# A change to a kernel

A Trainium2 kernel in raw Bass. Each change is traced through the code before it is run; then its result is given, and at the end why.

## The reference

~~~python
import numpy as np
import jax
import jax.numpy as jnp
def _softmax(x, axis=-1):
    return jax.nn.softmax(x, axis=axis)
def _gelu(x):
    return jax.nn.gelu(x, approximate=True)
def _silu(x):
    return jax.nn.silu(x)
def _sigmoid(x):
    return jax.nn.sigmoid(x)
def _layernorm(x, axis=-1, eps=1e-05):
    m = jnp.mean(x, axis=axis, keepdims=True)
    v = jnp.var(x, axis=axis, keepdims=True)
    return (x - m) / jnp.sqrt(v + eps)
def _scatter_add(tgt, idx, src, axis=0):
    return tgt.at[idx].add(src)
def _segment_sum(src, seg, n):
    return jax.ops.segment_sum(src, seg, n)
kernel_name = 'mk_adj_preln_d1_adj_r2_c8da03'
def setup_inputs(seed: int=0):
    np.random.seed(seed)
    _w = jnp.asarray
    def _rec_inputs():
        import jax
        import jax.numpy as jnp
        _gk = jax.random.key(seed)
        x = -0.006082 + 1.001 * jax.random.normal(jax.random.fold_in(_gk, 1), (8192, 64), jnp.float32)
        _a = jax.random.bernoulli(jax.random.fold_in(_gk, 2), 0.000488281, (8192, 8192))
        adj = _a.astype(jnp.int32)
        return (x, adj)
    x, adj = _rec_inputs()
    def _L0_gnn_setup():
        import jax, jax.numpy as jnp
        import numpy as np
        ALPHA = 0.2
        NEG_INF = -9000000000000000.0
        key = jax.random.key(seed)
        k1, k2, k3, k4 = jax.random.split(key, 4)
        N, F_IN, F_OUT = (512, 64, 64)
        h = jax.random.normal(k1, (N, F_IN), dtype=jnp.float32)
        adj = jax.random.randint(k2, (N, N), 0, 2, dtype=jnp.int32)
        lim_W = 1.414 * np.sqrt(6.0 / (F_IN + F_OUT))
        W = jax.random.uniform(k3, (F_IN, F_OUT), minval=-lim_W, maxval=lim_W, dtype=jnp.float32)
        lim_a = 1.414 * np.sqrt(6.0 / (2 * F_OUT + 1))
        a = jax.random.uniform(k4, (2 * F_OUT, 1), minval=-lim_a, maxval=lim_a, dtype=jnp.float32)
        return {'h': h, 'adj': adj, 'W': W, 'a': a}
    _L0_gnn_all = _L0_gnn_setup()
    _L0_gnn_in = {k: v for k, v in _L0_gnn_all.items() if k in ('W', 'a')}
    del _L0_gnn_all
    return {'x': x, 'adj': adj, 'L0_gnn_W': _L0_gnn_in['W'], 'L0_gnn_a': _L0_gnn_in['a']}
def reference(x, adj, L0_gnn_W, L0_gnn_a):
    import jax
    import jax.numpy as jnp
    def _L0_gnn_ref(h, adj, W, a):
        import jax, jax.numpy as jnp
        import numpy as np
        ALPHA = 0.2
        NEG_INF = -9000000000000000.0
        F_OUT = W.shape[1]
        Wh = h @ W
        a1, a2 = (a[:F_OUT, 0], a[F_OUT:, 0])
        e = (Wh @ a1)[:, None] + (Wh @ a2)[None, :]
        e = jax.nn.leaky_relu(e, negative_slope=ALPHA)
        scores = jnp.where(adj > 0, e, jnp.float32(NEG_INF))
        attention = jax.nn.softmax(scores, axis=1)
        h_prime = attention @ Wh
        return jax.nn.elu(h_prime)
    h = jnp.maximum(_layernorm(x, axis=-1), 0.0)
    x = x + _L0_gnn_ref(h, adj, L0_gnn_W, L0_gnn_a)
    return x
_drawn_inputs = setup_inputs
def setup_inputs(seed=0):
    import zlib
    import numpy as np
    out = dict(_drawn_inputs(seed))
    spreads = {}
    factors = {}
    for name, (base, spread) in spreads.items():
        noise = np.random.default_rng([zlib.crc32(name.encode()), seed]).standard_normal(out[name].shape)
        drawn = base * np.exp(spread * noise) if base else spread * noise
        out[name] = jnp.asarray(drawn.astype(out[name].dtype))
    for name, factor in factors.items():
        out[name] = (out[name] * factor).astype(out[name].dtype)
    return out
~~~

## The kernel

This version passes the check below. Parts that the changes do not touch are left out, as marked.

~~~python
from contextlib import ExitStack
import concourse.bass as bass
from concourse import mybir
ALU = mybir.AluOpType
ACT = mybir.ActivationFunctionType
AX = mybir.AxisListType
F32 = mybir.dt.float32
BF16 = mybir.dt.bfloat16
F16 = mybir.dt.float16
F8 = mybir.dt.float8e4
I32 = mybir.dt.int32
I8 = mybir.dt.int8
U8 = mybir.dt.uint8
P = 128
ALPHA = 0.2
EPS = 1e-5
TOP = 2.0 ** 15
LEAST = 2.0 ** -14
SPLIT = 2.0 ** 11
MASKED = -4.5e16
EDGE = 0xC0
DOWN = 0x40404040
def build_gat(nc, x, adj, W, a, out, s_nodes):
    N, F = x.shape
    FE = F + 1
    FX = F + 2
    FP = 2 * FE
    JB = N // P
    HB = JB // 2
    NW = JB // 2
    UW = N // 2
    TW = UW // 2
    UT = UW // TW
    RT = 8
    RM = 4
    RC = 4
    BU = 8
    PU = BU // 2
    NU = NW * PU
    NI = NU // BU
    GU = UW // (2 * P)
    KE = 4
    NR = 4
    RR = JB // NR
    PR = RR // 2
    HP = PR // 2
    TR = 8
    assert JB % (2 * NR) == 0 and NU % BU == 0 and 2 * F == P and HP % 2 == 0 and RT == UT * PU
    ctx = ExitStack()
    with ctx:
        def sb(name, shape, dt=F32):
            return ctx.enter_context(nc.sbuf_tensor(name, shape, dt))
        def sem(name):
            return ctx.enter_context(nc.semaphore(name))
        adj_ring = sb("adj_ring", [P, RT, TW], I32)
        code = sb("code", [P, RM, UW], U8)
        work = sb("work", [P, 8, UW], U8)
        ups, codeT, sign = work[:, 0:2], work[:, 2:6], work[:, 6:8]
        trow = sb("trow", [P, N])
        Wh = sb("Wh", [P, JB, FX])
        V = sb("V", [P, JB, 2 * FP], F16)
        lows = sb("lows", [P, 2, 2, 2, FE])
        parts = sb("parts", [P, 2, 2, 2, FE])
        sums = sb("sums", [P, KE, FE])
        flat = work[:, :, :].rearrange("p r w -> p (r w)").bitcast(F32)
        xh = flat[:, 0:JB * F].rearrange("p (r f) -> p r f", f=F)
        sq = flat[:, JB * F:2 * JB * F].rearrange("p (r f) -> p r f", f=F)
        Y = flat[:, 0:4 * RR * F].rearrange("p (b h r f) -> p b h r f", b=2, h=2, f=F)
# ... lines 69 to 73 left out
        WT = sb("WT", [F, P])
# ... lines 75 to 77 left out
        eps = sb("eps", [P, 1])
        stat = lows[:, :, :, :, :].rearrange("p o k s f -> p (o k s f)")[:, 0:5 * JB].rearrange("p (n j) -> p n j", j=JB)
        ext = sb("ext", [P, 3])
        norm2 = sb("norm2", [F, 1])
# ... lines 82 to 87 left out
        ab = sb("ab", [P, JB])
# ... lines 89 to 99 left out
        psum = ctx.enter_context(nc.psum_tensor("psum", [P, 8, 512], F32))
        unitT = [psum[:, 2 * i:2 * i + 2, :].rearrange("p b w -> p (b w)") for i in range(2)]
# ... lines 102 to 113 left out
        s_nm = sem("minus_mean_ready")
        s_xc = sem("centred")
# ... lines 116 to 118 left out
        s_rstd = sem("reciprocal_ready")
        s_Wcopy = sem("W_copied")
        s_hT = sem("hT_in_psum")
        s_hTc = sem("hT_copied")
# ... lines 123 to 130 left out
        s_norm = sem("norms_of_W_step")
        s_sq2 = sem("bound_ready")
        s_u = sem("u_written")
        s_us = sem("u_scaled")
        s_yy = sem("exponents_ready")
        s_ns = sem("minus_s_ready")
        s_ab = sem("alpha_beta_ready")
        s_umin = sem("umin_ready")
        s_flag = sem("flag_ready")
        s_Y = sem("Y_ready")
        s_hi = sem("high_parts_ready")
        s_lo = sem("low_parts_ready")
        s_uhi = sem("high_parts_of_u_ready")
        s_ulo = sem("low_parts_of_u_ready")
        s_tp = sem("t_of_a_round_in_psum")
        s_trow = sem("t_of_a_round_on_all_partitions")
        s_total = sem("total_in_psum")
        s_adj = [sem(f"adj_loaded_{t}") for t in range(RT)]
        s_edge = sem("edge_codes_of_a_tile_written")
        s_sign = sem("signs_written")
        s_code = sem("codes_of_a_unit_written")
        s_T = sem("unit_transposed")
        s_codeT = sem("transposed_unit_copied")
        s_up = sem("ups_written")
        s_mult = sem("unit_multiplied")
        s_acc = [sem(f"sums_of_pair_taken_{i}") for i in range(2)]
        s_low = sem("low_parts_of_sums_copied")
        s_sum2 = sem("sums_of_block_ready")
        s_lone = sem("rows_without_an_edge_found")
        s_fix = sem("rows_without_an_edge_filled")
        s_rden = sem("denominators_inverted")
        s_hp = sem("means_ready")
        s_neg = sem("minus_negative_part_ready")
# ... lines 164 to 169 left out
        ONE = 1
        TWO = 2
# ... lines 172 to 174 left out
        def block_and_half(k):
            return k % 2, k % PU // 2
        def pair(c):
            return hT[:, c * P:(c + 1) * P]
        def out_of(r):
            return slice(r * RR, (r + 1) * RR)
        with nc.Block() as block:
            @block.sync
            def _(sp):
                xs = x.rearrange("(g p b) f -> p g b f", p=P, b=2)
                with nc.allow_non_contiguous_dma(reason="pairs of rows of x, 512 bytes each"):
                    for r in range(NR):
                        sp.dma_start(xh[:, out_of(r), :].rearrange("p (g b) f -> p g b f", b=2),
                                     xs[:, r * PR:(r + 1) * PR]).then_inc(s_x[r], 16)
                def load(w, t):
                    b, h = block_and_half(t // UT)
                    col = h * UW + t % UT * TW
                    sp.dma_start(adj_ring[:, t, :], adj_v[w, b, :, col:col + TW] if isinstance(w, int) else
                                 adj_v[bass.ds(w, 1), b, :, col:col + TW].rearrange("o p j -> p (o j)"))\
                        .then_inc(s_adj[t], 16)
                for t in range(RT):
                    load(0, t)
                with sp.Fori(1, NW) as w:
                    for t in range(RT):
                        sp.wait_ge(s_edge, w * RT + t - RT + 1)
                        load(w, t)
            @block.gpsimd
            def _(pool):
                nc.gpsimd.memset(ident[:, :], 0.0).then_inc(s_id0, 1)
                nc.gpsimd.memset(identb[:, :], 0.0).then_inc(s_id0, 1)
                nc.gpsimd.memset(ones[:, :], 1.0).then_inc(s_const, 1)
                nc.gpsimd.memset(Wx[:, :], 0.0).then_inc(s_const, 1)
                nc.gpsimd.memset(eps[:, :], EPS).then_inc(s_const, 1)
                nc.gpsimd.memset(tot[:, F:FE], float(N)).then_inc(s_const, 1)
                nc.gpsimd.memset(ext[:, 2:3], 0.0).then_inc(s_const, 1)
                pool.wait_ge(s_id0, 2)
                for m in (ident, identb):
                    nc.gpsimd.affine_select(out=m[:, :], in_=m[:, :], compare_op=ALU.not_equal, fill=1.0, base=0,
                                            pattern=[[-1, P]], channel_multiplier=1).then_inc(s_const, 1)
                pool.wait_ge(s_const, 7)
                pool.wait_ge(s_w, 48)
                nc.gpsimd.tensor_copy(Wx[0:F, 0:F], W2[0:F, :]).then_inc(s_Wcopy, 1)
                nc.gpsimd.tensor_copy(Wx[F:P, FX:FX + F], W2[F:P, :]).then_inc(s_Wcopy, 1)
                def body(i):
                    if i:
                        pool.wait_ge(s_pos, i)
                        pool.wait_ge(s_out, 16 * i)
                    pool.dma_start(xg[:, :, :].rearrange("p (w b) f -> p w b f", b=2), x_i[i]).then_inc(s_xg, 16)
                    pool.wait_ge(s_res, i + 1)
                    pool.dma_start(out_i[i], res[:, :, :].rearrange("p (w b) f -> p w b f", b=2)).then_inc(s_out, 16)
                for i in range(NI):
                    body(i)
                pool.wait_ge(s_out, 16 * NI)
            @block.scalar
            def _(act):
                act.sem_inc(s_codeT, TWO)
                for h in range(2):
                    act.dma_start(W2[h * F:(h + 1) * F, :], W).then_inc(s_w, 16)
                with nc.allow_non_contiguous_dma(reason="128 numbers"):
                    act.dma_start(a_sb[:, :], a.rearrange("(c f) o -> f (c o)", c=2)).then_inc(s_w, 16)
                def squares(b):
                    act.wait_ge(s_xc, b + 1)
                    nc.scalar.activation(sq[:, out_of(b)], xh[:, out_of(b)], ACT.Square).then_inc(s_sq, 1)
                def copy_hT(b):
                    act.wait_ge(s_hT, b + 1)
                    nc.scalar.activation(hT[:, b * PR * P:(b + 1) * PR * P].rearrange("p (b w) -> p b w", b=2),
                                         hT_ps[b % 2], ACT.Relu).then_inc(s_hTc, 1)
                def deviation(b):
                    act.wait_ge(s_var, b + 1)
                    nc.scalar.activation(stat[:, 3, out_of(b)], stat[:, 2, out_of(b)], ACT.Sqrt, bias=eps[:, :],
                                         scale=1.0 / F).then_inc(s_std, 1)
                act.wait_ge(s_wp, 1)
                nc.scalar.activation(WT[:, :], psum[0:F, 7, 0:P], ACT.Copy).then_inc(s_wt, 1)
                squares(0)
                act.wait_ge(s_wp, 2)
                act.wait_ge(s_Wcopy, 2)
                nc.scalar.activation(Wx[0:F, F:FX], psum[0:F, 7, P:P + 2], ACT.Copy).then_inc(s_wx, 1)
                nc.scalar.activation(Wx[F:P, FX + F:2 * FX], psum[F:P, 7, P:P + 2], ACT.Copy).then_inc(s_wx, 1)
                copy_hT(0)
                act.wait_ge(s_const, 7)
# ... lines 255 to 259 left out
                act.wait_ge(s_norm, 2)
                nc.scalar.activation(ext[0:F, 2:3], norm2[:, :], ACT.Sqrt, scale=float(F)).then_inc(s_sq2, 1)
                def spread(r):
                    act.wait_ge(s_tp, r + 1)
                    nc.scalar.activation(trow[:, r * TR * P:(r + 1) * TR * P].rearrange("p (g q b) -> p g b q", q=P, b=2),
                                         t_ps[r % 3].rearrange("p (g b q) -> p g b q", q=P, b=2), ACT.Copy)\
                        .then_inc(s_trow, 1)
                def high_parts(r):
                    for h in range(2):
                        act.wait_ge(s_Y, 2 * r + h + 1)
                        nc.scalar.activation(V[:, out_of(r), h * FP:h * FP + F], Y[:, r % 2, h], ACT.Copy,
                                             scale=1.0 / SPLIT).then_inc(s_hi, 1)
                spread(0)
# ... lines 273 to 279 left out
                for h in range(2):
                    nc.scalar.activation(V[:, :, h * FP + F], uu[:, 2 + h], ACT.Copy, scale=1.0 / SPLIT).then_inc(s_uhi, 1)
                def step(i, k):
                    b, h = block_and_half(k)
                    B = (i * 2 + k // PU) * 2 + b
                    nc.scalar.activation(sign[:, k % 2].bitcast(I8), trow[:, h * UW:(h + 1) * UW], ACT.Sign,
                                         bias=ns[:, B:B + 1] if isinstance(B, int) else ns[:, bass.ds(B, 1)],
                                         scale=-1.0).then_inc(s_sign, 1)
                def copy_unit(i, k):
                    act.wait_ge(s_mult, i * BU + k + 1)
                    act.wait_ge(s_T, RM + i * BU + k + 1)
                    nc.scalar.copy(codeT[:, k % RC].bitcast(I32), unitT[k % 2].bitcast(I32)).then_inc(s_codeT, 1)
                def copy_lows(i, o):
                    act.wait_ge(s_mult, RC + (i * 2 + o + 1) * PU)
                    nc.scalar.activation(lows[:, o], acc_pair[o].rearrange("p k (s l f) -> p k s l f", s=2, l=2)[:, :, :, 1],
                                         ACT.Copy, scale=1.0 / SPLIT).then_inc(s_low, 1)
                def negative_part(i):
                    act.wait_ge(s_hp, i + 1)
                    nc.scalar.activation(neg[:, :, :], hp, ACT.Relu, scale=-1.0).then_inc(s_neg, 1)
                    act.wait_ge(s_neg, i + 1)
                    nc.scalar.activation(neg[:, :, :], neg[:, :, :], ACT.Exp, scale=-1.0).then_inc(s_exp, 1)
                spread(3)
                high_parts(0)
# ... lines 303 to 313 left out
                act.wait_ge(s_yy, 2)
                nc.scalar.activation(ab[:, :], yy[:, :], ACT.Exp).then_inc(s_ab, 1)
                nc.scalar.activation(umin[:, :], lim[:, 1:2], ACT.Exp, bias=lim[:, 3:4], scale=-1.0)\
                    .then_inc(s_umin, 1)
# ... lines 318 to 320 left out
                def body(i, first=False, last=False):
                    for k in range(BU):
                        if not (last and k + 1 >= BU):
                            copy_unit(i, k + 1)
                        if k == 1 and not first:
                            copy_lows(i - 1, 1)
                        if k == 5:
                            copy_lows(i, 0)
                        if not (last and k + 3 >= BU):
                            step(i, k + 3)
                        if k == 4 and not first:
                            negative_part(i - 1)
                body(0, first=True)
                with act.Fori(1, NI - 1) as i:
                    body(i)
                body(NI - 1, last=True)
                copy_lows(NI - 1, 1)
                negative_part(NI - 1)
            @block.vector
            def _(dve):
                dve.sem_inc(s_code, TWO)
                dve.sem_inc(s_acc[0], ONE)
                def centre(b):
                    r = out_of(b)
                    dve.wait_ge(s_x[b], 16)
                    nc.vector.reduce_sum(stat[:, 0, r], xh[:, r], axis=AX.X).then_inc(s_sum, 1)
                    dve.wait_ge(s_sum, b + 1)
                    nc.vector.tensor_scalar(stat[:, 1, r], stat[:, 0, r], -1.0 / F, None, ALU.mult).then_inc(s_nm, 1)
                    dve.wait_ge(s_nm, b + 1)
                    nc.vector.tensor_tensor(xh[:, r], xh[:, r], stat[:, 1, r].unsqueeze(2).to_broadcast([P, RR, F]),
                                            ALU.add).then_inc(s_xc, 1)
                def variance(b):
                    dve.wait_ge(s_sq, b + 1)
                    nc.vector.reduce_sum(stat[:, 2, out_of(b)], sq[:, out_of(b)], axis=AX.X).then_inc(s_var, 1)
                def copy_Wh(b):
                    r = out_of(b)
                    dve.wait_ge(s_std, b + 1)
                    nc.vector.reciprocal(stat[:, 4, r], stat[:, 3, r]).then_inc(s_rstd, 1)
                    dve.wait_ge(s_rstd, b + 1)
                    for i in range(2):
                        r = slice(b * RR + i * 2 * HP, b * RR + (i + 1) * 2 * HP)
                        dve.wait_ge(s_Wh, 2 * b + i + 1)
                        nc.vector.tensor_tensor(Wh[:, r, :].rearrange("p (b j) f -> p b j f", b=2),
                                                Wh_ps[i][:, :, 0:HP * FX].rearrange("p b (j f) -> p b j f", f=FX),
                                                stat[:, 4, r].rearrange("p (b j) -> p b j", b=2).unsqueeze(3)
                                                .to_broadcast([P, 2, HP, FX]), ALU.mult).then_inc(s_Whc, 1)
                def edges(i, k):
                    dve.wait_ge(s_T, i * BU + k + 1)
                    t = k % PU * UT
                    for c in range(UT):
                        dve.wait_ge(s_adj[t + c], (i * 2 + k // PU) * 16 + 16)
                    nc.vector.tensor_scalar(code[:, k % RM, :], adj_ring[:, t:t + UT, :].rearrange("p t w -> p (t w)"), 0.0,
                                            float(EDGE), ALU.is_gt, ALU.mult).then_inc(s_edge, UT)
                def codes(i, k):
                    dve.wait_ge(s_edge, (i * BU + k + 1) * UT)
                    dve.wait_ge(s_sign, i * BU + k + 1)
                    mine = code[:, k % RM].bitcast(I32)
                    nc.vector.scalar_tensor_tensor(out=mine, in0=sign[:, k % 2].bitcast(I32), scalar=DOWN, in1=mine,
                                                   op0=ALU.bitwise_xor, op1=ALU.bitwise_and).then_inc(s_code, 1)
                def find_ups(i, k):
                    dve.wait_ge(s_codeT, TWO + i * BU + k + 1)
                    dve.wait_ge(s_mult, i * BU + k + RC - 1)
                    nc.vector.tensor_scalar(ups[:, k % 2].bitcast(I32), codeT[:, k % RC].bitcast(I32), 1, DOWN,
                                            ALU.logical_shift_right, ALU.bitwise_and).then_inc(s_up, 1)
                def take_sums(i, o):
                    w = i * 2 + o
                    dve.wait_ge(s_low, w + 1)
                    nc.vector.tensor_tensor(parts[:, o], lows[:, o], acc_pair[o].rearrange("p k (s l f) -> p k s l f", s=2, l=2)
                                            [:, :, :, 0], ALU.add).then_inc(s_acc[o], 1)
                    dve.wait_ge(s_acc[o], ONE + i + 1)
                    for k in range(2):
                        B = w * 2 + k
                        nc.vector.scalar_tensor_tensor(out=sums[:, o * 2 + k], in0=parts[:, o, k, 1],
                                                       scalar=ab[:, B:B + 1] if isinstance(B, int) else ab[:, bass.ds(B, 1)],
                                                       in1=parts[:, o, k, 0], op0=ALU.mult, op1=ALU.add).then_inc(s_sum2, 1)
                def divide(i):
                    dve.wait_ge(s_sum2, (i + 1) * KE)
                    nc.vector.scalar_tensor_tensor(out=fill[:, :, :], in0=sums[:, :, F:FE].to_broadcast([P, KE, FE]),
                                                   scalar=0.0, in1=tot[:, :].unsqueeze(1).to_broadcast([P, KE, FE]),
                                                   op0=ALU.is_equal, op1=ALU.mult).then_inc(s_lone, 1)
                    dve.wait_ge(s_lone, i + 1)
                    nc.vector.tensor_tensor(sums[:, :, :], sums[:, :, :], fill[:, :, :], ALU.add).then_inc(s_fix, 1)
                    dve.wait_ge(s_fix, i + 1)
                    nc.vector.reciprocal(rden[:, :], sums[:, :, F]).then_inc(s_rden, 1)
                    dve.wait_ge(s_rden, i + 1)
                    nc.vector.tensor_tensor(hp, sums[:, :, 0:F],
                                            rden[:, :].unsqueeze(2).to_broadcast([P, KE, F]), ALU.mult).then_inc(s_hp, 1)
                def result(i):
                    dve.wait_ge(s_xg, i * 16 + 16)
                    dve.wait_ge(s_exp, i + 1)
                    nc.vector.scalar_tensor_tensor(out=hp, in0=hp, scalar=0.0, in1=xg[:, :, :],
                                                   op0=ALU.max, op1=ALU.add).then_inc(s_pos, 1)
                    dve.wait_ge(s_pos, i + 1)
                    nc.vector.scalar_tensor_tensor(out=res[:, :, :], in0=neg[:, :, :], scalar=-1.0, in1=hp,
                                                   op0=ALU.add, op1=ALU.add).then_inc(s_res, 1)
                centre(0)
                centre(1)
                variance(0)
                centre(2)
                variance(1)
                copy_Wh(0)
                centre(3)
                variance(2)
                copy_Wh(1)
                variance(3)
                dve.wait_ge(s_wt, 1)
                nc.vector.tensor_tensor(WT2[:, :], WT[:, 0:F], WT[:, 0:F], ALU.mult).then_inc(s_norm, 1)
                dve.wait_ge(s_norm, 1)
                nc.vector.reduce_sum(norm2[:, :], WT2[:, :], axis=AX.X).then_inc(s_norm, 1)
                copy_Wh(2)
                copy_Wh(3)
                dve.wait_ge(s_Whc, 2 * NR)
                t_all = Wh[:, :, F + 1]
                nc.vector.tensor_reduce(ext[:, 0:1], t_all, AX.X, ALU.max).then_inc(s_ext, 1)
                nc.vector.tensor_reduce(ext[:, 1:2], t_all, AX.X, ALU.min).then_inc(s_ext, 1)
                dve.wait_ge(s_ext, 2)
                nc.vector.tensor_scalar(ext[:, 1:2], ext[:, 1:2], -1.0, None, ALU.mult).then_inc(s_ext, 1)
                dve.wait_ge(s_extp, 1)
                nc.vector.tensor_reduce(ext2[:, 0:1], psum[0:3, 7, 0:P], AX.X, ALU.max).then_inc(s_ext, 1)
                dve.wait_ge(s_ext, 4)
                nc.vector.tensor_scalar(extd[:, :], ident[0:3, 0:3], ext2[:, 0:1], None, ALU.mult).then_inc(s_ext, 1)
                dve.wait_ge(s_extp, 2)
                nc.vector.tensor_copy(lim[:, 0:3], psum[:, 7, P:P + 3]).then_inc(s_ext, 1)
# ... lines 444 to 446 left out
                nc.vector.tensor_scalar(lim[:, 5:6], lim[:, 2:3], 1.0, 1.0 / (TOP * SPLIT), ALU.max,
                                        ALU.mult).then_inc(s_lim, 1)
                dve.wait_ge(s_lim, 1)
                nc.vector.reciprocal(lim[:, 6:7], lim[:, 5:6]).then_inc(s_lim, 1)
                nc.vector.tensor_scalar(ns[:, :], Wh[:, :, F], -1.0, None, ALU.mult).then_inc(s_ns, 1)
                dve.wait_ge(s_u, 2)
                dve.wait_ge(s_lim, 2)
                nc.vector.tensor_scalar(uu[:, 2:4], uu[:, 0:2], lim[:, 6:7], None, ALU.mult).then_inc(s_us, 1)
                def low_parts(r):
                    for h in range(2):
                        o = h * FP
                        dve.wait_ge(s_hi, 2 * r + h + 1)
                        nc.vector.scalar_tensor_tensor(out=V[:, out_of(r), o + FE:o + FE + F],
                                                       in0=V[:, out_of(r), o:o + F], scalar=-SPLIT, in1=Y[:, r % 2, h],
                                                       op0=ALU.mult, op1=ALU.add).then_inc(s_lo, 1)
                def products(r):
                    for h in range(2):
                        if r >= 2:
                            dve.wait_ge(s_lo, 2 * (r - 2) + h + 1)
                        nc.vector.tensor_tensor(Y[:, r % 2, h], Wh[:, out_of(r), 0:F],
                                                uu[:, 2 + h, out_of(r)].unsqueeze(2).to_broadcast([P, RR, F]),
                                                ALU.mult).then_inc(s_Y, 1)
                dve.wait_ge(s_us, 1)
                products(0)
# ... lines 471 to 475 left out
                for h in range(2):
                    dve.wait_ge(s_uhi, h + 1)
                    nc.vector.scalar_tensor_tensor(out=V[:, :, h * FP + FE + F], in0=V[:, :, h * FP + F], scalar=-SPLIT,
                                                   in1=uu[:, 2 + h], op0=ALU.mult, op1=ALU.add).then_inc(s_ulo, 1)
                codes(0, 0)
                products(2)
# ... lines 482 to 484 left out
                low_parts(2)
                low_parts(3)
                s_all = Wh[:, :, F]
                nc.vector.tensor_scalar(yy[:, :], s_all, lim[:, 0:1], -(1 - ALPHA), ALU.add, ALU.mult).then_inc(s_yy, 1)
                dve.wait_ge(s_yy, 1)
                nc.vector.tensor_scalar(yy[:, :], yy[:, :], 0.0, None, ALU.min).then_inc(s_yy, 1)
                dve.wait_ge(s_total, 1)
                nc.vector.tensor_reduce(tot[:, 0:F], total_ps.rearrange("p (r f) -> p f r", f=F), AX.X, ALU.add)\
                    .then_inc(s_acc[1], ONE)
                dve.wait_ge(s_umin, 1)
                nc.vector.tensor_scalar(flag[:, :], umin[:, :], lim[:, 6:7], LEAST * SPLIT, ALU.mult, ALU.is_lt)\
                    .then_inc(s_flag, 1)
                def body(i, first=False, last=False):
                    for k in range(BU):
                        if not (last and k + 2 >= BU):
                            codes(i, k + 2)
                        find_ups(i, k)
                        if not (last and k + 3 >= BU):
                            edges(i, k + 3)
                        if k == 2 and not first:
                            take_sums(i - 1, 1)
                            divide(i - 1)
                        if k == 5 and not first:
                            result(i - 1)
                        if k == 6:
                            take_sums(i, 0)
                dve.wait_ge(s_lo, 2 * NR)
                dve.wait_ge(s_ab, 1)
                body(0, first=True)
                with dve.Fori(1, NI - 1) as i:
                    body(i)
                body(NI - 1, last=True)
                take_sums(NI - 1, 1)
                divide(NI - 1)
                result(NI - 1)
            @block.tensor
            def _(pe):
                pe.sem_inc(s_T, RM)
                pe.sem_inc(s_mult, RC)
                pe.wait_ge(s_w, 48)
                pe.wait_ge(s_const, 7)
                nc.tensor.transpose(psum[0:F, 7, 0:P], W2[:, :], ident[:, :]).then_inc(s_wp, 1)
                pe.wait_ge(s_wt, 1)
                nc.tensor.matmul(psum[:, 7, P:P + 2], WT[:, :], a_sb[:, :], start=True, stop=True).then_inc(s_wp, 1)
                def transpose_round(b):
                    pe.wait_ge(s_xc, b + 1)
                    if b >= 2:
                        pe.wait_ge(s_hTc, b - 1)
                    for c in range(PR):
                        r = 2 * (b * PR + c)
                        last = nc.tensor.transpose(hT_ps[b % 2][:, c // 4, (c % 4) * P:(c % 4 + 1) * P],
                                                   xh[:, r:r + 2, :].rearrange("p r f -> p (r f)"), ident[:, :])
                    last.then_inc(s_hT, 1)
                def Wh_half_rounds(b):
                    pe.wait_ge(s_hTc, b + 1)
                    for i in range(2):
                        if b:
                            pe.wait_ge(s_Whc, 2 * b + i - 1)
                        for c in range(HP):
                            last = nc.tensor.matmul(Wh_ps[i][:, c // (HP // 2), (c % (HP // 2)) * 2 * FX:
                                                             (c % (HP // 2) + 1) * 2 * FX],
                                                    pair(b * PR + i * HP + c), Wx[:, :], start=True, stop=True)
                        last.then_inc(s_Wh, 1)
# ... lines 548 to 553 left out
                def t_round(r):
                    if r >= 3:
                        pe.wait_ge(s_trow, r - 2)
                    for j in range(TR):
                        last = nc.tensor.transpose(t_ps[r % 3][:, j * P:(j + 1) * P],
                                                   Wh[:, r * TR + j, F + 1:FX].to_broadcast([P, P]), ident[:, :])
                    last.then_inc(s_tp, 1)
                pe.wait_ge(s_hTc, NR)
                pe.wait_ge(s_Whc, 2 * NR)
                t_round(0)
                pe.wait_ge(s_ext, 3)
# ... lines 565 to 570 left out
                    t_round(r)
                for g in range(JB // TR):
                    last = nc.tensor.matmul(total_ps.rearrange("p (r f) -> p r f", f=F), ones[:, :],
                                            Wh[:, g * TR:(g + 1) * TR, 0:F], start=g == 0, stop=g == JB // TR - 1)
                last.then_inc(s_total, 1)
                for r in range(4, JB // TR):
                    t_round(r)
                def transpose_unit(i, k):
                    pe.wait_ge(s_codeT, i * BU + k + 1)
                    pe.wait_ge(s_code, TWO + i * BU + k + 1)
                    mine = code[:, k % RM].bitcast(BF16)
                    into = unitT[k % 2].bitcast(BF16)
                    for g in range(GU):
                        last = nc.tensor.transpose(into[:, g * P:(g + 1) * P], mine[:, g * P:(g + 1) * P], identb[:, :])
                    last.then_inc(s_T, 1)
                def multiply_unit(i, k):
                    b, h = block_and_half(k)
                    o = k // PU
                    sums_of = acc[o][b]
                    if k % PU == 0:
                        pe.wait_ge(s_acc[o], ONE + i)
                    pe.wait_ge(s_up, i * BU + k + 1)
                    pe.sem_inc(s_go, 1)
                    up8, down8 = [m.bitcast(F8).rearrange("p (g q b) -> p g b q", q=P, b=2)
                                  for m in (ups[:, k % 2], codeT[:, k % RC])]
                    for j in range(HB):
                        jb = h * HB + j
                        nc.tensor.matmul(sums_of[:, 0:FP], up8[:, j // 2, j % 2], V[:, jb, 0:FP],
                                         start=h == 0 and j == 0, stop=False, skip_group_check=True)
                        last = nc.tensor.matmul(sums_of[:, FP:2 * FP], down8[:, j // 2, j % 2], V[:, jb, FP:2 * FP],
                                                start=False, stop=h == 1 and j == HB - 1, skip_group_check=True)
                    last.then_inc(s_mult, 1)
                def body(i, last=False):
                    for k in range(BU):
                        if not (last and k + 2 >= BU):
                            transpose_unit(i, k + 2)
                        multiply_unit(i, k)
                pe.wait_ge(s_trow, JB // TR)
                transpose_unit(0, 0)
                transpose_unit(0, 1)
                pe.wait_ge(s_lo, 2 * NR)
                pe.wait_ge(s_ulo, 2)
                with pe.Fori(0, NI - 1) as i:
# ... lines 614 to 616 left out
        A = ring[:, 0:N]
# ... lines 618 to 622 left out
        Q = N // NR
        DSTEPS = 9
        def probT_round(r):
            return probT[:, r * Q:(r + 1) * Q], half[r % 2]
# ... lines 627 to 640 left out
        def needed(engine):
            return engine.value_load(flag[0:1, 0:1], min_val=0, max_val=1) != 0
        def rows(what, w, b):
            return what[bass.ds(w, 1), b].rearrange("o p j -> p (o j)")
        x_b = x.rearrange("(w p b) f -> w b p f", p=P, b=2)
        out_b = out.rearrange("(w p b) f -> w b p f", p=P, b=2)
        with nc.Block() as general:
            @general.sync
            def _(sp):
                with sp.If(needed(sp)):
                    sp.sem_inc(g_out, ONE)
                    with sp.Fori(0, NW) as w:
                        for b in range(2):
                            sp.wait_ge(g_read, ONE + w * 2 + b)
                            sp.dma_start(A, rows(adj_v, w, b)).then_inc(g_adj, 16)
                            sp.wait_ge(g_res, ONE + w * 2 + b)
                            sp.dma_start(xt, rows(x_b, w, b)).then_inc(g_x, 16)
            @general.scalar
            def _(act):
                with act.If(needed(act)):
                    with act.Fori(0, NW) as w:
                        for b in range(2):
                            i = w * 2 + b
                            act.wait_ge(g_dve, i * DSTEPS + 6)
                            for r in range(NR):
                                nc.scalar.activation(score[:, r * Q:(r + 1) * Q], score[:, r * Q:(r + 1) * Q], ACT.Exp,
                                                     bias=rowmax[:, :]).then_inc(g_prob, 1)
                            for r in (1, 3):
                                act.wait_ge(g_round, i * NR + r + 1)
                                nc.scalar.activation(*probT_round(r), ACT.Copy).then_inc(g_odd, 1)
                            act.wait_ge(g_dve, i * DSTEPS + 9)
                            nc.scalar.activation(negt, negt, ACT.Exp).then_inc(g_neg, 1)
                            act.wait_ge(g_res, ONE + i + 1)
                            act.dma_start(rows(out_b, w, b), rest).then_inc(g_out, 16)
                    act.wait_ge(g_out, ONE + 16 * JB)
            @general.vector
            def _(dve):
                with dve.If(needed(dve)):
                    dve.sem_inc(g_read, ONE)
                    dve.sem_inc(g_res, ONE)
                    dve.sem_inc(g_even, ONE)
                    nc.vector.tensor_copy(Wh1[:, :, 0:F], Wh[:, :, 0:F]).then_inc(g_Wh1, 1)
                    nc.vector.memset(Wh1[:, :, F:FE], 1.0).then_inc(g_Wh1, 1)
                    with dve.Fori(0, NW) as w:
                        for b in range(2):
                            i = w * 2 + b
                            def after(k):
                                dve.wait_ge(g_dve, i * DSTEPS + k)
                            dve.wait_ge(g_adj, i * 16 + 16)
                            nc.vector.tensor_scalar(score, A, 0.0, None, ALU.is_gt).then_inc(g_read, 1)
                            dve.wait_ge(g_read, ONE + i + 1)
                            nc.vector.tensor_scalar(score, score, -1.0, -MASKED, ALU.add, ALU.mult).then_inc(g_dve, 1)
                            after(1)
                            nc.vector.tensor_tensor(score, score, trow[:, :], ALU.add).then_inc(g_dve, 1)
                            after(2)
                            nc.vector.tensor_scalar(score, score, Wh[:, bass.ds(i, 1), F], None, ALU.add)\
                                .then_inc(g_dve, 1)
                            after(3)
                            nc.vector.scalar_tensor_tensor(out=score, in0=score, scalar=ALPHA, in1=score, op0=ALU.mult,
                                                           op1=ALU.max).then_inc(g_dve, 1)
                            after(4)
                            nc.vector.tensor_reduce(rowmax[:, :], score, AX.X, ALU.max).then_inc(g_dve, 1)
                            after(5)
                            nc.vector.tensor_scalar(rowmax[:, :], rowmax[:, :], -1.0, None, ALU.mult).then_inc(g_dve, 1)
                            for r in (0, 2):
                                dve.wait_ge(g_round, i * NR + r + 1)
                                nc.vector.tensor_copy(*probT_round(r)).then_inc(g_even, 1)
                            dve.wait_ge(g_acc, i + 1)
                            nc.vector.reciprocal(rdent[:, :], acc1[:, F:FE]).then_inc(g_dve, 1)
                            after(7)
                            nc.vector.tensor_scalar(hpt, acc1[:, 0:F], rdent[:, :], None, ALU.mult).then_inc(g_dve, 1)
                            after(8)
                            nc.vector.tensor_scalar(negt, hpt, 0.0, None, ALU.min).then_inc(g_dve, 1)
                            dve.wait_ge(g_neg, i + 1)
                            nc.vector.tensor_scalar(hpt, hpt, 0.0, -1.0, ALU.max, ALU.add).then_inc(g_fin, 1)
                            dve.wait_ge(g_fin, i * 2 + 1)
                            nc.vector.tensor_tensor(hpt, hpt, negt, ALU.add).then_inc(g_fin, 1)
                            dve.wait_ge(g_fin, i * 2 + 2)
                            dve.wait_ge(g_x, i * 16 + 16)
                            dve.wait_ge(g_out, ONE + i * 16)
                            nc.vector.tensor_tensor(rest, hpt, xt, ALU.add).then_inc(g_res, 1)
            @general.tensor
            def _(pe):
                with pe.If(needed(pe)):
                    pe.wait_ge(g_Wh1, 2)
                    with pe.Fori(0, NW) as w:
                        for b in range(2):
                            i = w * 2 + b
                            pe.wait_ge(g_res, ONE + i)
                            for r in range(NR):
                                pe.wait_ge(g_prob, i * NR + r + 1)
                                if r == 2:
                                    pe.wait_ge(g_even, ONE + i * 2 + 1)
                                if r == 3:
                                    pe.wait_ge(g_odd, i * 2 + 1)
                                for j in range(RR):
                                    jb = r * RR + j
                                    c = jb // 2 * 2 * P + jb % 2
                                    last = nc.tensor.transpose(half[r % 2][:, j * P:(j + 1) * P],
                                                               score[:, c:c + 2 * P - 1:2], ident[:, :])
                                last.then_inc(g_round, 1)
                            pe.wait_ge(g_even, ONE + i * 2 + 2)
                            pe.wait_ge(g_odd, i * 2 + 2)
                            for jb in range(JB):
                                last = nc.tensor.matmul(acc1, probT[:, jb * P:(jb + 1) * P], Wh1[:, jb, :],
                                                        start=jb == 0, stop=jb == JB - 1)
                            last.then_inc(g_acc, 1)
_INS = ["x", "adj", "L0_gnn_W", "L0_gnn_a"]
def kernel(**inputs):
# ... lines 750 to 754 left out
    for name in _INS:
        v = np.ascontiguousarray(inputs[name])
        arrays[f"in_{name}"] = v
        args.append(nc.dram_tensor(f"in_{name}", v.shape, mybir.dt.from_np(v.dtype), kind="ExternalInput").ap())
    y = nc.dram_tensor("out_y", arrays["in_x"].shape, F32, kind="ExternalOutput").ap()
    s_nodes = nc.dram_tensor("s_nodes", [arrays["in_x"].shape[0]], F32, kind="Internal").ap()
# ... lines 761 to 764 left out
~~~

## The check

Each version is built for the chip and then run in the instruction-level simulator with its race detector on. The run must end, and the outputs must be finite and agree with the reference within bounds. A version can fail by a data race, a semaphore race, a deadlock, NaN or inf, wrong values, a read of memory that it has not written, or a refusal by the build. The simulator fills memory that was never written with NaN and refuses most reads of bytes that still belong to an earlier tile.

## Change 1, to the kernel above

~~~diff
--- before.py
+++ after.py
@@ -18,8 +18,12 @@
 LEAST = 2.0 ** -14
 SPLIT = 2.0 ** 11
 MASKED = -4.5e16
-EDGE = 0xC0
-DOWN = 0x40404040
+NONE = 0x70
+TAG = 0x42424242
+UP = 0x40404040
+DOWN = 0x30303030
+UP_VALUE = 2.0
+DOWN_VALUE = 0.5
 def build_gat(nc, x, adj, W, a, out, s_nodes):
     N, F = x.shape
     FE = F + 1
@@ -33,7 +37,6 @@
     UT = UW // TW
     RT = 8
     RM = 4
-    RC = 4
     BU = 8
     PU = BU // 2
     NU = NW * PU
@@ -55,7 +58,7 @@
         adj_ring = sb("adj_ring", [P, RT, TW], I32)
         code = sb("code", [P, RM, UW], U8)
         work = sb("work", [P, 8, UW], U8)
-        ups, codeT, sign = work[:, 0:2], work[:, 2:6], work[:, 6:8]
+        ups, downs, codeT, sign = work[:, 0:2], work[:, 2:4], work[:, 4:6], work[:, 6:8]
         trow = sb("trow", [P, N])
         Wh = sb("Wh", [P, JB, FX])
         V = sb("V", [P, JB, 2 * FP], F16)
@@ -137,6 +140,7 @@
         s_ab = sem("alpha_beta_ready")
         s_umin = sem("umin_ready")
         s_flag = sem("flag_ready")
+        s_abs = sem("alpha_beta_scaled")
         s_Y = sem("Y_ready")
         s_hi = sem("high_parts_ready")
         s_lo = sem("low_parts_ready")
@@ -151,7 +155,7 @@
         s_code = sem("codes_of_a_unit_written")
         s_T = sem("unit_transposed")
         s_codeT = sem("transposed_unit_copied")
-        s_up = sem("ups_written")
+        s_ud = sem("ups_or_downs_written")
         s_mult = sem("unit_multiplied")
         s_acc = [sem(f"sums_of_pair_taken_{i}") for i in range(2)]
         s_low = sem("low_parts_of_sums_copied")
@@ -211,10 +215,20 @@
                 for m in (ident, identb):
                     nc.gpsimd.affine_select(out=m[:, :], in_=m[:, :], compare_op=ALU.not_equal, fill=1.0, base=0,
                                             pattern=[[-1, P]], channel_multiplier=1).then_inc(s_const, 1)
+                def centre(b):
+                    pool.wait_ge(s_nm, b + 1)
+                    nc.gpsimd.tensor_tensor(xh[:, out_of(b)], xh[:, out_of(b)],
+                                            stat[:, 1, out_of(b)].unsqueeze(2).to_broadcast([P, RR, F]), ALU.add)\
+                        .then_inc(s_xc, 1)
                 pool.wait_ge(s_const, 7)
                 pool.wait_ge(s_w, 48)
                 nc.gpsimd.tensor_copy(Wx[0:F, 0:F], W2[0:F, :]).then_inc(s_Wcopy, 1)
                 nc.gpsimd.tensor_copy(Wx[F:P, FX:FX + F], W2[F:P, :]).then_inc(s_Wcopy, 1)
+                pool.wait_ge(s_Wcopy, 2)
+                for b in range(NR):
+                    if b:
+                        pool.wait_ge(s_xc, b)
+                    centre(b)
                 def body(i):
                     if i:
                         pool.wait_ge(s_pos, i)
@@ -286,11 +300,11 @@
                                          bias=ns[:, B:B + 1] if isinstance(B, int) else ns[:, bass.ds(B, 1)],
                                          scale=-1.0).then_inc(s_sign, 1)
                 def copy_unit(i, k):
-                    act.wait_ge(s_mult, i * BU + k + 1)
+                    act.wait_ge(s_ud, i * 2 * BU + 2 * k + 2)
                     act.wait_ge(s_T, RM + i * BU + k + 1)
-                    nc.scalar.copy(codeT[:, k % RC].bitcast(I32), unitT[k % 2].bitcast(I32)).then_inc(s_codeT, 1)
+                    nc.scalar.activation(codeT[:, k % 2].bitcast(F32), unitT[k % 2], ACT.Copy).then_inc(s_codeT, 1)
                 def copy_lows(i, o):
-                    act.wait_ge(s_mult, RC + (i * 2 + o + 1) * PU)
+                    act.wait_ge(s_mult, TWO + (i * 2 + o + 1) * PU)
                     nc.scalar.activation(lows[:, o], acc_pair[o].rearrange("p k (s l f) -> p k s l f", s=2, l=2)[:, :, :, 1],
                                          ACT.Copy, scale=1.0 / SPLIT).then_inc(s_low, 1)
                 def negative_part(i):
@@ -339,16 +353,14 @@
             @block.vector
             def _(dve):
                 dve.sem_inc(s_code, TWO)
+                dve.sem_inc(s_ud, 2 * TWO)
                 dve.sem_inc(s_acc[0], ONE)
-                def centre(b):
+                def means(b):
                     r = out_of(b)
                     dve.wait_ge(s_x[b], 16)
                     nc.vector.reduce_sum(stat[:, 0, r], xh[:, r], axis=AX.X).then_inc(s_sum, 1)
                     dve.wait_ge(s_sum, b + 1)
                     nc.vector.tensor_scalar(stat[:, 1, r], stat[:, 0, r], -1.0 / F, None, ALU.mult).then_inc(s_nm, 1)
-                    dve.wait_ge(s_nm, b + 1)
-                    nc.vector.tensor_tensor(xh[:, r], xh[:, r], stat[:, 1, r].unsqueeze(2).to_broadcast([P, RR, F]),
-                                            ALU.add).then_inc(s_xc, 1)
                 def variance(b):
                     dve.wait_ge(s_sq, b + 1)
                     nc.vector.reduce_sum(stat[:, 2, out_of(b)], sq[:, out_of(b)], axis=AX.X).then_inc(s_var, 1)
@@ -370,18 +382,19 @@
                     for c in range(UT):
                         dve.wait_ge(s_adj[t + c], (i * 2 + k // PU) * 16 + 16)
                     nc.vector.tensor_scalar(code[:, k % RM, :], adj_ring[:, t:t + UT, :].rearrange("p t w -> p (t w)"), 0.0,
-                                            float(EDGE), ALU.is_gt, ALU.mult).then_inc(s_edge, UT)
+                                            float(NONE), ALU.is_le, ALU.mult).then_inc(s_edge, UT)
                 def codes(i, k):
                     dve.wait_ge(s_edge, (i * BU + k + 1) * UT)
                     dve.wait_ge(s_sign, i * BU + k + 1)
                     mine = code[:, k % RM].bitcast(I32)
-                    nc.vector.scalar_tensor_tensor(out=mine, in0=sign[:, k % 2].bitcast(I32), scalar=DOWN, in1=mine,
-                                                   op0=ALU.bitwise_xor, op1=ALU.bitwise_and).then_inc(s_code, 1)
-                def find_ups(i, k):
+                    nc.vector.scalar_tensor_tensor(out=mine, in0=sign[:, k % 2].bitcast(I32), scalar=TAG, in1=mine,
+                                                   op0=ALU.bitwise_xor, op1=ALU.bitwise_or).then_inc(s_code, 1)
+                def ups_and_downs(i, k):
                     dve.wait_ge(s_codeT, TWO + i * BU + k + 1)
-                    dve.wait_ge(s_mult, i * BU + k + RC - 1)
-                    nc.vector.tensor_scalar(ups[:, k % 2].bitcast(I32), codeT[:, k % RC].bitcast(I32), 1, DOWN,
-                                            ALU.logical_shift_right, ALU.bitwise_and).then_inc(s_up, 1)
+                    dve.wait_ge(s_mult, i * BU + k + 1)
+                    for bits, part in ((UP, ups), (DOWN, downs)):
+                        nc.vector.tensor_scalar(part[:, k % 2].bitcast(I32), codeT[:, k % 2].bitcast(I32), bits, bits,
+                                                ALU.bitwise_and, ALU.bitwise_xor).then_inc(s_ud, 1)
                 def take_sums(i, o):
                     w = i * 2 + o
                     dve.wait_ge(s_low, w + 1)
@@ -413,13 +426,11 @@
                     dve.wait_ge(s_pos, i + 1)
                     nc.vector.scalar_tensor_tensor(out=res[:, :, :], in0=neg[:, :, :], scalar=-1.0, in1=hp,
                                                    op0=ALU.add, op1=ALU.add).then_inc(s_res, 1)
-                centre(0)
-                centre(1)
+                for b in range(NR):
+                    means(b)
                 variance(0)
-                centre(2)
                 variance(1)
                 copy_Wh(0)
-                centre(3)
                 variance(2)
                 copy_Wh(1)
                 variance(3)
@@ -491,6 +502,8 @@
                 dve.wait_ge(s_total, 1)
                 nc.vector.tensor_reduce(tot[:, 0:F], total_ps.rearrange("p (r f) -> p f r", f=F), AX.X, ALU.add)\
                     .then_inc(s_acc[1], ONE)
+                dve.wait_ge(s_ab, 1)
+                nc.vector.tensor_scalar(ab[:, :], ab[:, :], UP_VALUE / DOWN_VALUE, None, ALU.mult).then_inc(s_abs, 1)
                 dve.wait_ge(s_umin, 1)
                 nc.vector.tensor_scalar(flag[:, :], umin[:, :], lim[:, 6:7], LEAST * SPLIT, ALU.mult, ALU.is_lt)\
                     .then_inc(s_flag, 1)
@@ -498,7 +511,7 @@
                     for k in range(BU):
                         if not (last and k + 2 >= BU):
                             codes(i, k + 2)
-                        find_ups(i, k)
+                        ups_and_downs(i, k)
                         if not (last and k + 3 >= BU):
                             edges(i, k + 3)
                         if k == 2 and not first:
@@ -509,7 +522,7 @@
                         if k == 6:
                             take_sums(i, 0)
                 dve.wait_ge(s_lo, 2 * NR)
-                dve.wait_ge(s_ab, 1)
+                dve.wait_ge(s_abs, 1)
                 body(0, first=True)
                 with dve.Fori(1, NI - 1) as i:
                     body(i)
@@ -520,7 +533,7 @@
             @block.tensor
             def _(pe):
                 pe.sem_inc(s_T, RM)
-                pe.sem_inc(s_mult, RC)
+                pe.sem_inc(s_mult, TWO)
                 pe.wait_ge(s_w, 48)
                 pe.wait_ge(s_const, 7)
                 nc.tensor.transpose(psum[0:F, 7, 0:P], W2[:, :], ident[:, :]).then_inc(s_wp, 1)
@@ -589,10 +602,10 @@
                     sums_of = acc[o][b]
                     if k % PU == 0:
                         pe.wait_ge(s_acc[o], ONE + i)
-                    pe.wait_ge(s_up, i * BU + k + 1)
+                    pe.wait_ge(s_ud, 2 * TWO + (i * BU + k + 1) * 2)
                     pe.sem_inc(s_go, 1)
-                    up8, down8 = [m.bitcast(F8).rearrange("p (g q b) -> p g b q", q=P, b=2)
-                                  for m in (ups[:, k % 2], codeT[:, k % RC])]
+                    up8, down8 = [m[:, k % 2].bitcast(F8).rearrange("p (g q b) -> p g b q", q=P, b=2)
+                                  for m in (ups, downs)]
                     for j in range(HB):
                         jb = h * HB + j
                         nc.tensor.matmul(sums_of[:, 0:FP], up8[:, j // 2, j % 2], V[:, jb, 0:FP],
~~~

### Trace

1. Inventory, in diff order.
- Constants: EDGE goes; NONE, TAG, UP, DOWN=0x30303030, UP_VALUE and DOWN_VALUE come. RC goes.
- `work` becomes ups 0-1, downs 2-3, codeT 4-5, sign 6-7.
- `s_abs` is new; `s_up` becomes `s_ud`.
- Pool gets `centre`, after the Wx copies.
- ACT: `copy_unit` waits on `s_ud`, has ring 2 and copies as F32; `copy_lows` uses TWO.
- DVE: `s_ud` starts at 4; `centre` becomes `means`; edges, codes and `ups_and_downs` use the new encoding; the prologue is reordered; `ab` is scaled by 4; `s_abs` is waited on before the body.
- PE: `s_mult` starts at 2, `multiply_unit` waits on `s_ud`, and operands come from ups and downs.

2. Encoding. ACT computes Sign(-(s+t)): positive e gives 0xFF, negative 0x01, zero 0x00. XOR with 0x42 gives 0xBD, 0x43, 0x42. `ALU.is_le, ALU.mult` with 0x70 gives 0x70 without an edge and 0 with one. OR leaves edges at BD/43/42 and makes non-edges FD/73/72.
   - UP: (x & 0x40) ^ 0x40. BD gives 0x40; 43, 42, FD, 73 and 72 give 0.
   - DOWN: (x & 0x30) ^ 0x30. BD gives 0; 43 and 42 give 0x30; FD, 73 and 72 give 0.
   As float8e4 with bias 7, 0x40 is 2.0 and 0x30 is 0.5, matching the named values.

3. Are the immediates exact? 0x42424242 is no fp32 integer. The Trainium skill (DVE scalar operands) states that in bit-vector mode an immediate is a raw 32-bit pattern and AND, OR and XOR are exact. Both ops in `codes` and in `ups_and_downs` are bitwise, so this closes.

4. Does the F32 copy change bits? `unitT[k % 2]` is two banks, 1024 F32; `codeT[:, k % 2].bitcast(F32)` is 4096/4 = 1024. The top byte is one of BD, 43, 42, FD, 73, 72. The largest exponent, from FD with the next bit, is 250 or 251, never 255, and the smallest is far from 0. Every word is a finite normal, and Copy with scale 1 keeps it. The same holds for bf16 halves in the transpose: 0xFDFD is finite.

5. Scaling of sums. Up sums are 2U, down sums 0.5D. `in0=parts[:, o, k, 1]`, times `ab` (now 4ab), plus `parts[:, o, k, 0]` gives 2U + 2ab·D. Numerator and denominator share the factor 2. An edgeless row still sums to 0, and `fill` supplies tot and N. The ratio is correct.

6. `ab` ordering. ACT writes it with `s_ab`; DVE waits for `s_ab` 1, scales in place, increments `s_abs`, and waits for it before the body. Could that early wait deadlock? ACT issues the ab Exp after `s_yy` 2, which DVE has already issued, and before umin, on which DVE waits next anyway. No new cycle.

7. codeT ring of 2. `copy_unit` waits `s_ud >= 16i + 2k + 2`, from a start of 4. Unit 0 needs 2 and unit 1 needs 4, both prepaid. Unit 2 needs 6, which is 4 plus both ops of unit 0. In iteration 5, unit 3 (n=43) needs 88 = 4 + 2·42, so unit 41 is done. The last unit, 127, needs 256 = 4 + 2·126, unit 125 done. Only DVE increments it.

8. ups and downs ring. DVE waits `s_mult >= n + 1`, start 2: unit 2 needs 3, multiply 0 done; unit 127 needs 128, multiply 125 done. PE waits `s_ud` 4 + 2(n+1): unit 0 needs 6, both parts written; unit 127 needs 260, the final value. `copy_lows(0,0)` needs 2+4 = 6, multiplies 0-3 done; the last needs 2+128 = 130, the final count.

9. PSUM and sign reuse. `transpose_unit` n waits `s_codeT` n+1 from 2, so copy n-2 is complete. `step(i, k + 3)` has no wait of its own; it follows `copy_unit(k+1)`, whose `s_T` wait implies `s_code` for unit k+1, the previous reader of that sign slot.

10. Can the tighter ring lock? DVE trip k: codes(k+2) needs sign(k+2), behind copy(k), which needs ud(k-2) and T(k). T(k) sits on PE after multiply(k-3), which needs ud(k-3). All are earlier DVE work. ud(k) needs multiply(k-2), fed by ud(k-2). At k=4 multiply waits for `s_acc[1]`, given at DVE k=2 after `copy_lows(i-1,1)` at ACT k=1, which needs the previous iteration's unit 7. At k=6, `take_sums(i,0)` needs multiply 3. No cycle.

11. Aliasing in `work`. xh and Y take 16384 bytes, slots 0-3; sq takes slots 4-7. ups and downs are written only after `dve.wait_ge(s_lo, 2 * NR)`, when Y is consumed. codeT now overlaps sq, last read by `variance`. The copy waits for the transpose, hence for `codes(0, 0)`, which DVE executes after `copy_Wh(3)`. That waited for `s_std` 4, hence `s_var` 4. Closed.

12. Centring on Pool. The operands are SBUF F32, legal for GpSimd. `pool.wait_ge(s_nm, b + 1)` follows `s_sum`, so the reduce has read xh and the DMA has landed. Readers on ACT and PE wait for `s_xc`. The later DVE write of Y over xh follows `s_sq` 4, which follows `s_xc` 4; the PE readers precede `s_Wh`. stat aliases lows, written long after `s_xc` 4. Pool's start needs only `s_id0`, `s_const` and DMAs; `s_Wcopy` is served before centring, so `squares(0)` cannot hold it.

13. Removed DVE waits. Only the `s_nm` wait and the add went; Pool took both. `means(0..3)` depend on `s_x` alone, and moving means(3) before `copy_Wh(0)` removes dependencies.

14. Left-out lines 303-313, 318-320, 471-475 and 614-616 hold prologue and loop calls; they are not judged.

15. Forecast. No fault was found in values, counts or order. The riskiest new access is the ACT overwrite of a two-deep codeT slot, closed by `act.wait_ge(s_ud, i * 2 * BU + 2 * k + 2)`. Next is the fp32 copy of bit codes, closed by the TAG bytes. A pass is expected.

Verdict before the run: it passes the check (chance of passing: 86 in 100).

### Result

The version passed the check. It also gave the right result on a Trainium2 chip.

## Why change 1 passed

A near version failed with a data race:

~~~text
PsumBankConflict: PSUM bank conflict (core 0): DVE READ(psum) and the earlier Activation READ(psum) both use PSUM bank 0, partitions 0-31, and nothing orders them: the earlier instruction is Activation instruction #356 and engine DVE is only synchronized with Activation instructions through #355.
Prior Instruction I-510 : ACT TensorCopy wait:S[unit_transposed]>=131 out=[dt.int32@work_set+4096:[[8192, 128], [1, 1024]]] in=[dt.int32@psum_set:[[4096, 128], [1, 1024]]]  update:S[transposed_unit_copied]++1
[cut]
~~~

From that version to this one (the hunks that bear on the fault; 14 others are left out):

~~~diff
--- before.py
+++ after.py
@@ -287,9 +301,9 @@
                                          scale=-1.0).then_inc(s_sign, 1)
                 def copy_unit(i, k):
-                    act.wait_ge(s_mult, i * BU + k + 1)
+                    act.wait_ge(s_ud, i * 2 * BU + 2 * k + 2)
                     act.wait_ge(s_T, RM + i * BU + k + 1)
-                    nc.scalar.copy(codeT[:, k % RC].bitcast(I32), unitT[k % 2].bitcast(I32)).then_inc(s_codeT, 1)
+                    nc.scalar.activation(codeT[:, k % 2].bitcast(F32), unitT[k % 2], ACT.Copy).then_inc(s_codeT, 1)
                 def copy_lows(i, o):
-                    act.wait_ge(s_mult, RC + (i * 2 + o + 1) * PU)
+                    act.wait_ge(s_mult, TWO + (i * 2 + o + 1) * PU)
                     nc.scalar.activation(lows[:, o], acc_pair[o].rearrange("p k (s l f) -> p k s l f", s=2, l=2)[:, :, :, 1],
                                          ACT.Copy, scale=1.0 / SPLIT).then_inc(s_low, 1)
@@ -372,16 +383,17 @@
                         dve.wait_ge(s_adj[t + c], (i * 2 + k // PU) * 16 + 16)
                     nc.vector.tensor_scalar(code[:, k % RM, :], adj_ring[:, t:t + UT, :].rearrange("p t w -> p (t w)"), 0.0,
-                                            float(EDGE), ALU.is_gt, ALU.mult).then_inc(s_edge, UT)
+                                            float(NONE), ALU.is_le, ALU.mult).then_inc(s_edge, UT)
                 def codes(i, k):
                     dve.wait_ge(s_edge, (i * BU + k + 1) * UT)
                     dve.wait_ge(s_sign, i * BU + k + 1)
                     mine = code[:, k % RM].bitcast(I32)
-                    nc.vector.scalar_tensor_tensor(out=mine, in0=sign[:, k % 2].bitcast(I32), scalar=DOWN, in1=mine,
-                                                   op0=ALU.bitwise_xor, op1=ALU.bitwise_and).then_inc(s_code, 1)
-                def find_ups(i, k):
-                    dve.wait_ge(s_T, RM + i * BU + k + 1)
-                    dve.wait_ge(s_mult, i * BU + k + RC - 1)
-                    nc.vector.tensor_scalar(ups[:, k % 2].bitcast(I32), unitT[k % 2].bitcast(I32), 1, DOWN,
-                                            ALU.logical_shift_right, ALU.bitwise_and).then_inc(s_up, 1)
+                    nc.vector.scalar_tensor_tensor(out=mine, in0=sign[:, k % 2].bitcast(I32), scalar=TAG, in1=mine,
+                                                   op0=ALU.bitwise_xor, op1=ALU.bitwise_or).then_inc(s_code, 1)
+                def ups_and_downs(i, k):
+                    dve.wait_ge(s_codeT, TWO + i * BU + k + 1)
+                    dve.wait_ge(s_mult, i * BU + k + 1)
+                    for bits, part in ((UP, ups), (DOWN, downs)):
+                        nc.vector.tensor_scalar(part[:, k % 2].bitcast(I32), codeT[:, k % 2].bitcast(I32), bits, bits,
+                                                ALU.bitwise_and, ALU.bitwise_xor).then_inc(s_ud, 1)
                 def take_sums(i, o):
                     w = i * 2 + o
@@ -579,5 +591,4 @@
                 def transpose_unit(i, k):
                     pe.wait_ge(s_codeT, i * BU + k + 1)
-                    pe.wait_ge(s_up, i * BU + k + 1)
                     pe.wait_ge(s_code, TWO + i * BU + k + 1)
                     mine = code[:, k % RM].bitcast(BF16)
~~~

The easiest place to break is the read of a transposed unit. In the near version `copy_unit` and `find_ups` both wait until `s_T` covers the unit and for an earlier count of `s_mult`, then both read `unitT[k % 2]`, and in the last two units, where `codes(i, k + 2)` with its wait for `s_sign` is skipped, neither waits for the other.

The message shows this. I-510 waits for `unit_transposed` 131 = RM + 126 + 1, so it is unit 126 (i = 15, k = 6), whose `unitT[0]` starts in bank 0. The DVE access is likely `find_ups` of the same unit. DVE was synchronized only through #355, not #356.

The message treats two unordered reads of one bank as a conflict. The Trainium skill's PSUM page agrees: ScalarE-read with VectorE-read collides on one bank and quadrant.

Here only ACT reads `unitT`. `ups_and_downs` waits for `dve.wait_ge(s_codeT, TWO + i * BU + k + 1)` and reads `codeT[:, k % 2]` in SBUF. The kernel before the change already had that wait and an SBUF read in `find_ups`.

With one PSUM reader, `pe.wait_ge(s_codeT, i * BU + k + 1)` alone protects the refill of the banks. `act.wait_ge(s_ud, i * 2 * BU + 2 * k + 2)` protects the two-deep SBUF ring.

The trace in hindsight. The forecast was right. Steps 7 to 9 carry it: unit 43 needs 88 = 4 + 2·42, the last copy 256, the last multiply 260, and the PSUM refill follows copy n-2; all recount correctly. The gap is that step 15 ranked the `codeT` overwrite first, and no step asked whether ACT and DVE read one PSUM bank together, which is what the near version broke. The wait `s_codeT` in `ups_and_downs` was never quoted as the line against it. Steps 6, 10 and 11 lean partly on prologue and loop lines left out. The result settles the doubts over bit patterns through the F32 copy, raw immediates and the `ab` scaling for the inputs run; the chip's right result is stated separately.

To carry over. When a change alters who reads a transposed unit in PSUM, check that ACT and DVE reads of the same bank are ordered by a semaphore, or that one engine reads it and the other takes the SBUF copy after that copy's semaphore.
